# A change to a kernel

A Trainium2 kernel in raw Bass. Each change is traced through the code before it is run; then its result is given, and at the end why.

## The inputs

The reference program's inputs, by name, type and shape:

~~~text
x: float32 [6250, 128]
src: int32 [200000]
dst: int32 [200000]
edge_attr_3: float32 [200000, 3]
edge_type_50: int32 [200000]
edge_weight: float32 [200000]
L0_gnn_bases: float32 [4, 128, 128]
L0_gnn_comps: float32 [50, 4]
L0_gnn_alpha: float32 [50, 1]
L1_gnn_W_up0: float32 [32, 32]
L1_gnn_W_up1: float32 [32, 32]
L1_gnn_mlp_w0: float32 [8, 64]
L1_gnn_mlp_b0: float32 [64]
L1_gnn_mlp_w1: float32 [64, 64]
L1_gnn_mlp_b1: float32 [64]
L1_gnn_mlp_w2: float32 [64, 128]
L1_gnn_mlp_b2: float32 [128]
L1_gnn_W_out0: float32 [64, 32]
L1_gnn_W_out1: float32 [64, 32]
~~~

## The kernel

This version passes the check below. Parts that the changes do not touch are left out, as marked.

~~~python
import numpy as np
import concourse.bass as bass
import concourse.mybir as mybir
from contextlib import ExitStack
F32, BF16, I32 = mybir.dt.float32, mybir.dt.bfloat16, mybir.dt.int32
ALU = mybir.AluOpType
ACT = mybir.ActivationFunctionType
AXX = mybir.AxisListType.X
P = 128
D = 128
NODES = 6250
NT = -(-NODES // P) + 1
NPAD = NT * P
EDGES = 200000
TPS = 4
RING = 8
GROUPS = 16
TILES = 1568
PASSES = TILES // (TPS * RING)
STEPS = TILES // TPS
BLOCKS = 13
COLS = BLOCKS * P
WIN = P // 4
LEAD = 8
QUARTER = STEPS // 4
STEP_EDGES = TPS * P
ACCS = 2 * TPS
SLOTS = 5
FIRST = 6
EARLY = 8
PAD_NODE = NODES
NB = 4
NREL = 50
CENTERS = 8
HID = 64
MUL = 32
GSLOT = 4
GSLOT0 = 2
CHUNK = 16
NCH = TILES // CHUNK
ADD_LEAD = 2
EPS = 1e-5
DB = 5
SQ3 = 3.0 ** 0.5
def build(nc, a, out):
    ctx = ExitStack()
    with ctx:
        def sb(name, shape, dt=F32):
            return ctx.enter_context(nc.sbuf_tensor(name, shape, dt))
        def ps(name, shape, dt=F32):
            return ctx.enter_context(nc.psum_tensor(name, shape, dt))
        def sem(name):
            return ctx.enter_context(nc.semaphore(name))
        def dram(name, shape):
            return nc.dram_tensor(name, shape, F32, kind="Internal").ap()
        ytab = dram("ytab", [NPAD, NB * D])
        xtab = dram("xtab", [NPAD, D])
# ... lines 58 to 61 left out
        arena = sb("arena", [P, 12800])
        emb = arena
        rows_i = arena[:, 0:BLOCKS * 5 * P].bitcast(I32)
        src_rows = rows_i[:, 0:BLOCKS * P].rearrange("q (j e) -> q j e", j=BLOCKS)
        dst_rows = rows_i[:, BLOCKS * P:2 * BLOCKS * P].rearrange("q (j e) -> q j e", j=BLOCKS)
        attr_rows = arena[:, 2 * BLOCKS * P:5 * BLOCKS * P].rearrange("q (j e) -> q j e", j=BLOCKS)
        TY0 = BLOCKS * 5 * P
        typ = arena[0:64, TY0:TY0 + 2 * CHUNK * P].bitcast(I32).rearrange("q (b e) -> q b e", b=2)
        accin = arena[:, 0:2 * ACCS * DB * D].rearrange("p (b r x) -> p b r x", b=2, r=ACCS)
        coef_mem = sb("coef_mem", [P, COLS * NB])
        coef = coef_mem[:, :].rearrange("p (t b) -> p t b", b=NB)
        mid = coef_mem[:, 0:2 * TPS * 2 * D].rearrange("p (s i x) -> p s i x", s=2, i=TPS)
        M0 = 2 * TPS * 2 * D
        hid0 = coef_mem[:, M0:M0 + 256]
        hid1 = coef_mem[:, M0 + 256:M0 + 512]
# ... lines 77 to 81 left out
        gat1 = gmem[:, 0:GSLOT * TPS * D].rearrange("p (s i x) -> p s i x", s=GSLOT, i=TPS)
        OH = 2 * CHUNK * P
# ... lines 84 to 99 left out
        above = coef_mem[:, M0 + 1664:M0 + 1920]
# ... lines 101 to 146 left out
        bank = [ps(f"bank{i}", [P, 512]) for i in range(8)]
# ... lines 148 to 170 left out
        h_done, h_turned, hT_out, node_mm, node_ev = (sem(k) for k in ("h_done", "h_turned", "hT_out", "node_mm", "node_ev"))
        st_tab = [sem(f"st_tab{n}") for n in range(SLOTS)]
        ld_acc = [sem("ld_acc0"), sem("ld_acc1")]
        acc_used, x_done = sem("acc_used"), sem("x_done")
# ... lines 175 to 178 left out
        emb_ld, emb_ld2, emb_b, emb_v, emb_a, emb_ok = (sem(k) for k in ("emb_ld", "emb_ld2", "emb_b", "emb_v", "emb_a", "emb_ok"))
# ... lines 180 to 184 left out
        COUNTS = {
# ... lines 186 to 190 left out
        K = {}
# ... lines 192 to 194 left out
        added = {"f0": added0, "g0": added0, "f1": added1, "g1": added1}
        got0, got1 = [sem(f"got0_{i}") for i in range(GSLOT0)], [sem(f"got1_{i}") for i in range(GSLOT)]
        got = {"g0": got0, "f1": got1, "g1": got1}
        win_in = [sem(f"win_in{i}") for i in range(TPS)]
        mids_own = [sem(f"mids_own{n}") for n in range(4)]
        MORE = {"pe": [chunk_mm, node_mm, rows_turned, h_turned, fold_t, fold_mm, coef_mm], "act": [hT_out, node_ev, coef_out, fold_c, emb_a, emb_ok, rows_kept],
                "dve": [x_done, acc_used, hots, typ_hots, emb_b, emb_v, sliced, unit_ok], "pool": [], "sp": []}
        def start(eng, who):
            for k, v in COUNTS.items():
                for n in v.get(who, "").split():
                    eng.sem_inc(K[f"f{k}"][n], LEAD)
            for s in MORE[who]:
                eng.sem_inc(s, LEAD)
            if who == "sp":
                for s in st_tab:
                    eng.sem_inc(s, 16 * LEAD)
        def steps(j, n):
            return j * RING + (n + LEAD)
        def hold(eng):
            eng.wait_ge(padded, 1)
        def window_flag(eng):
            eng.wait_ge(flag_ok, 1)
            return eng.value_load(flags[0:1, 0:1], min_val=0, max_val=8)
# ... lines 218 to 222 left out
        TYPES = CHUNK * P
        LASTTYPES = EDGES - (NCH - 1) * TYPES
        @block.sync
        def _(sp):
# ... lines 227 to 246 left out
            for q in range(GROUPS // 2):
                for h in range(2):
                    r = 2 * CENTERS * q + CENTERS * h
                    sp.dma_start(w_m0[r:r + CENTERS, q, HID * h:HID * (h + 1)], a["L1_gnn_mlp_w0"]).then_inc(ld_w0, 16)
            for h in range(2):
                r = slice(HID * h, HID * (h + 1))
# ... lines 253 to 260 left out
            for acc, w in [(x, D) for x in acc0] + [(acc1, 2 * D)]:
                k = NPAD * w // P // 800
                sp.dma_start(acc.rearrange("(p r) d -> p (r d)", p=P).rearrange("p (k x) -> p k x", k=k),
                             zero[:, :].unsqueeze(1).to_broadcast([P, k, 800])).then_inc(zeroed, 16)
            def types(b, e0, n=TYPES):
                sp.dma_start(typ[:, b, 0:n], a["edge_type_50"].rearrange("(o e) -> o e", o=1)[:, bass.ds(e0, n)].to_broadcast([64, n])).then_inc(ld_typ[b], 16)
            types(0, 0)
            types(1, TYPES)
            def tables(tab, w):
                with sp.Fori(0, NT // (2 * SLOTS)) as t:
                    for m in range(2 * SLOTS):
                        sp.wait_ge(node_ev, t * (2 * SLOTS) + (m + 1 + LEAD))
                        sp.dma_start(tab[bass.ds(t * (2 * SLOTS * P) + m * P, P), :], node_out[:, m % SLOTS, 0:w]).then_inc(st_tab[m % SLOTS], 16)
            tables(ytab, NB * D)
            flag = window_flag(sp)
            for b in range(SLOTS):
                sp.wait_ge(st_tab[b], 16 * (NT // SLOTS + LEAD))
            rows = ytab.rearrange("n (b d) -> (n b) d", b=NB)
            with sp.If(flag == 0):
                F = K["f0"]
                def window(j, q):
                    node = sp.value_load(base_row[0:1, bass.ds(j * RING + q, 1)], min_val=0, max_val=PAD_NODE)
                    sp.wait_ge(F["summed"], steps(j, q - TPS + 1))
                    sp.dma_start(win[:, q % TPS, :], rows[bass.ds(node * NB, P), :]).then_inc(win_in[q % TPS], 16)
                def one_pass(j, loads):
                    for q in range(RING):
                        window(j, q)
                        if q % 4 == 3 and q // 4 < len(loads):
                            b = q // 4
                            sp.wait_ge(F["hot_ok"], steps(j, q + 1))
                            types(b, *loads[b])
                with sp.Fori(0, PASSES - 2) as j:
                    one_pass(j, [(j * (2 * TYPES) + 2 * TYPES, TYPES), (j * (2 * TYPES) + 3 * TYPES, TYPES)])
                one_pass(PASSES - 2, [((NCH - 2) * TYPES, TYPES), ((NCH - 1) * TYPES, LASTTYPES)])
                one_pass(PASSES - 1, [(0, TYPES)])
                sp.wait_ge(F["hot_ok"], STEPS + 2 + LEAD)
                for i in range(ACCS):
                    sp.wait_ge(added["f0"][i], 16 * (STEPS // 2 + ADD_LEAD))
            with sp.Else():
                with sp.Fori(1, NCH // 2 - 1) as c:
                    for b in range(2):
                        sp.wait_ge(typ_hots, c * 2 + (b - 1 + LEAD))
                        types(b, c * (2 * TYPES) + b * TYPES)
                sp.wait_ge(typ_hots, NCH - 3 + LEAD)
# ... lines 305 to 308 left out
                for i in range(ACCS):
                    sp.wait_ge(added["g0"][i], 16 * (STEPS // 2 + ADD_LEAD))
            sp.sem_inc(layer_done[0], 1)
            def bring(k, b):
                for r in range(ACCS):
                    sp.dma_start(accin[:, b, r, :].rearrange("p (t d) -> p t d", t=DB),
                                 acc0[r][bass.ds(k * (DB * P), DB * P), :].rearrange("(t p) d -> p t d", p=P)).then_inc(ld_acc[b], 16)
            def store_block(k, b):
                for m in range(DB):
                    sp.wait_ge(node_ev, k * DB + (NT + m + 1 + LEAD))
                    sp.dma_start(xtab[bass.ds(k * (DB * P) + m * P, P), :], node_out[:, m, 0:D]).then_inc(st_tab[m], 16)
            def bring_next(k, b):
                sp.wait_ge(acc_used, k + (LEAD - 1))
                bring(k, b)
            BLK = NT // DB
# ... lines 324 to 326 left out
            with sp.Fori(0, BLK // 2 - 2) as k:
                for b in range(2):
                    bring_next(k * 2 + (b + 3), 1 - b)
                    store_block(k * 2 + b, b)
            bring_next(BLK - 1, 1)
            store_block(BLK - 4, 0)
            def emb_rows(c, m):
                r = 2 * CENTERS * (m // 2 * 4 + c) + CENTERS * (m % 2)
                return slice(r, r + CENTERS)
            def weights(p0, p1, done):
                for g in range(GROUPS):
                    c, m = g // 4, g % 4
                    e0, n = c * QUARTER * STEP_EDGES, min(p1, PASSES - (c == 3))
                    w = a["edge_weight"][e0 + p0 * 1024:e0 + n * 1024].rearrange("(j m e) -> m j e", m=4, e=256)
                    sp.dma_start(emb[emb_rows(c, m), p0 * 256:n * 256].rearrange("p (j e) -> p j e", e=256),
                                 w[m:m + 1].to_broadcast([CENTERS, n - p0, 256])).then_inc(done, 16)
            sp.wait_ge(acc_used, NT // DB + LEAD)
            weights(0, EARLY, emb_ld)
            for k in range(BLK - 3, BLK):
                store_block(k, k % 2)
            weights(EARLY, PASSES, emb_ld2)
            for m in range(2):
                e0 = EDGES // 1024 * 1024 + m * 256
                n = min(256, EDGES - e0)
                sp.dma_start(emb[emb_rows(3, m), (PASSES - 1) * 256:(PASSES - 1) * 256 + n],
                             a["edge_weight"].rearrange("(o e) -> o e", o=1)[:, e0:e0 + n].to_broadcast([CENTERS, n])).then_inc(emb_ld2, 16)
            with sp.If(flag == 0):
                sp.wait_ge(added["f1"][0], 16 * (QUARTER + ADD_LEAD))
                sp.wait_ge(K["f1"]["w_mm"], STEPS + 2 + LEAD)
            with sp.Else():
                sp.wait_ge(added["g1"][0], 16 * (TILES + ADD_LEAD))
                sp.wait_ge(K["g1"]["w_mm"], STEPS + 1 + LEAD)
            sp.sem_inc(layer_done[1], 1)
            for k in range(NT // DB):
# ... lines 361 to 370 left out
        def _(pool):
            start(pool, "pool")
            IX = bass.IndirectOffsetOnAxis
            def gather(k, tab, gat, slots, j, s):
                pool.wait_ge(K[k]["staged"], steps(j, s + 1))
                pool.sem_inc(K[k]["let_go"], 1)
                for i in range(TPS):
                    pool.indirect_dma_start(gat[:, s % slots, i, :], None, tab, IX(ap=gidx[:, s % RING, i:i + 1], axis=0)).then_inc(got[k][s % slots], 16)
            def add_step(k, j, q):
                S = K[k]
                pool.wait_ge(S["sidx_ok"], steps(j, q + 1))
                pool.wait_ge(S["sum_ok"], steps(j, q + 1))
                for i in range(TPS):
                    n = q % 2 * TPS + i
                    pool.wait_ge(added[k][n], j * (16 * RING // 2) + 16 * (q // 2 + ADD_LEAD))
                    pool.sem_inc(S["out_free" if i == TPS - 1 else "let_go"], 1)
                    pool.indirect_dma_start(acc0[n], IX(ap=sidx[:, q % TPS, i:i + 1], axis=0),
                                            sum_out0[:, q % TPS, i, :], None, compute_op=ALU.add).then_inc(added[k][n], 16)
            done = [0]
            def link(ins):
                done[0] += 1
                ins.then_inc(pool_own, 1)
                pool.wait_ge(pool_own, done[0])
            G_ = nc.gpsimd
# ... lines 395 to 404 left out
            pool.wait_ge(ld_w, 16 * 21)
            pool.wait_ge(ld_w0, 16 * GROUPS)
            link(G_.tensor_scalar(w_up[:, :], w_up[:, :], MUL ** -0.5, None, ALU.mult))
            link(G_.tensor_scalar(w_m0[:, :, :], w_m0[:, :, :], CENTERS ** 0.5, None, ALU.mult))
# ... lines 409 to 421 left out
            pool.wait_ge(wprep, 1)
            pool.wait_ge(zeroed, 16 * (ACCS + 1))
            for acc, s in zip(acc0 + [acc1], added0 + added1):
                for n in range(ADD_LEAD):
                    r = (NT - 1) * P + n * WIN
                    pool.dma_start(acc[r:r + WIN, 0:D], zero[0:WIN, 0:D]).then_inc(s, 16)
            flag = window_flag(pool)
            with pool.If(flag == 0):
                with pool.Fori(0, PASSES) as j:
                    for q in range(RING):
                        add_step("f0", j, q)
            with pool.Else():
                G = K["g0"]
                for b in range(SLOTS):
                    pool.wait_ge(st_tab[b], 16 * (NT // SLOTS + LEAD))
                pool.wait_ge(layer_in, 1)
                for s in range(GSLOT0 - 1):
                    gather("g0", ytab, gat0, GSLOT0, 0, s)
# ... lines 440 to 444 left out
                for n in range(GSLOT0):
                    pool.wait_ge(got["g0"][n], 16 * TPS * (STEPS // GSLOT0 + (n < GSLOT0 - 1)))
            pool.sem_inc(pool_done[0], 1)
            for b in range(SLOTS):
                pool.wait_ge(st_tab[b], 16 * (2 * (NT // SLOTS) + LEAD))
            with pool.If(flag == 0):
                F = K["f1"]
                for s in range(GSLOT - 1):
                    gather("f1", xtab, gat1, GSLOT, 0, s)
                with pool.Fori(0, PASSES) as j:
                    for q in range(RING):
                        pool.wait_ge(F["mids_ok"], steps(j, q))
                        gather("f1", xtab, gat1, GSLOT, j, q + GSLOT - 1)
                        if q % 4 == 3:
                            h = q // 4
                            pool.wait_ge(F["sum_ok"], j * 2 + (h + 1 + LEAD))
                            pool.wait_ge(added["f1"][0], j * 32 + 16 * (h + ADD_LEAD))
                            pool.sem_inc(F["let_go"], 1)
                            pool.indirect_dma_start(acc1, IX(ap=fidx[:, h:h + 1], axis=0), sum_out[:, h, 0, :], None,
                                                    compute_op=ALU.add).then_inc(added["f1"][0], 16)
                for n in range(GSLOT):
                    pool.wait_ge(got["f1"][n], 16 * TPS * (STEPS // GSLOT + (n < GSLOT - 1)))
            with pool.Else():
                G = K["g1"]
                for s in range(GSLOT - 1):
                    gather("g1", xtab, gat1, GSLOT, 0, s)
                with pool.Fori(0, PASSES) as j:
                    for q in range(RING):
# ... lines 473 to 476 left out
                        for i in range(TPS):
                            pool.wait_ge(added["g1"][0], j * (16 * RING * TPS) + 16 * (q * TPS + i + ADD_LEAD))
                            pool.sem_inc(G["let_go"], 1)
                            pool.indirect_dma_start(acc1, IX(ap=sidx[:, q % TPS, i:i + 1], axis=0), sum_out[:, q % 2, i, :], None,
                                                    compute_op=ALU.add).then_inc(added["g1"][0], 16)
                        pool.wait_ge(added["g1"][0], j * (16 * RING * TPS) + 16 * ((q + 1) * TPS + ADD_LEAD))
                        pool.sem_inc(G["out_free"], 1)
                for n in range(GSLOT):
                    pool.wait_ge(got["g1"][n], 16 * TPS * (STEPS // GSLOT + (n < GSLOT - 1)))
            pool.sem_inc(pool_done[1], 1)
        @block.scalar
        def _(act):
            start(act, "act")
            C = nc.scalar.copy
# ... lines 491 to 497 left out
            def roots(v, n):
                act.wait_ge(vec_done, n)
                nc.scalar.activation(v, v, ACT.Sqrt).then_inc(root_done, 1)
# ... lines 501 to 520 left out
            def node_rows(base, w):
                def scales(k, b):
                    r = slice(b * DB, (b + 1) * DB)
                    act.wait_ge(blk_var, k + 1)
                    nc.scalar.activation(rstd[:, r], rstd[:, r], ACT.Sqrt).then_inc(blk_root, 1)
                    hold(act)
                    act.wait_ge(blk_ok, k + 1)
                def norm(t, m):
                    n, i = t * (2 * SLOTS) + m, m % (2 * DB)
                    if m % DB == 0:
                        scales(t * 2 + m // DB, m // DB % 2)
                    hold(act)
                    act.wait_ge(h_turned, n + (LEAD - 1))
                    nc.scalar.activation(hrow[:, m % 2, :], xn[:, bass.ds(n, 1), :].rearrange("p o d -> p (o d)"), ACT.Relu,
                                         bias=nbias[:, i:i + 1], scale=rstd[:, i:i + 1]).then_inc(h_done, 1)
                def turned_copy(n, b):
                    act.wait_ge(node_mm, n + (base - 1 + LEAD))
                    act.wait_ge(h_turned, n + (1 + LEAD))
                    C(hrowT[:, b, :], bank[6 + b][:, 0:P]).then_inc(hT_out, 1)
                def evict(t, m):
                    act.wait_ge(node_mm, t * (2 * SLOTS) + (base + m + 1 + LEAD))
                    act.wait_ge(st_tab[m % SLOTS], t * 32 + 16 * (base // SLOTS + m // SLOTS + LEAD))
                    C(node_out[:, m % SLOTS, 0:w], bank[4 + m % 2][:, 0:w]).then_inc(node_ev, 1)
                def three(t, m, ahead=2):
                    if ahead > 1:
                        norm(t, m + 2)
                    if ahead > 0:
                        turned_copy(t * (2 * SLOTS) + (m + 1), 1 - m % 2)
                    evict(t, m)
                norm(0, 0)
                norm(0, 1)
                turned_copy(0, 0)
                with act.Fori(0, NT // (2 * SLOTS) - 1) as t:
                    for m in range(2 * SLOTS):
                        three(t, m)
                for m in range(2 * SLOTS):
                    three(NT // (2 * SLOTS) - 1, m, min(2, 2 * SLOTS - 1 - m))
            def unit_roots(j):
                act.wait_ge(unit_sq, j + 1)
                nc.scalar.activation(ulen[:, :], ulen[:, :], ACT.Sqrt).then_inc(unit_root, 1)
            flag = window_flag(act)
            with act.If(flag == 0):
                F = K["f0"]
# ... lines 564 to 573 left out
            with act.Else():
# ... lines 575 to 580 left out
                G = K["g0"]
                with act.Fori(0, PASSES) as j:
                    for q in range(RING):
                        if q == 4:
                            unit_roots(j)
                        hold(act)
                        act.wait_ge(got["g0"][q % GSLOT0], j * (16 * TPS * RING // GSLOT0) + 16 * TPS * (q // GSLOT0 + 1))
                        for i in range(TPS):
                            for b in range(NB):
                                g = gat0[:, q % GSLOT0, i, b * D:(b + 1) * D]
                                last = nc.scalar.mul(g, g, coef_mem[:, bass.ds(j * (RING * TPS * NB) + (q * TPS + i) * NB + b, 1)])
                        last.then_inc(G["scaled"], 1)
                        act.wait_ge(G["summed"], steps(j, q + 1))
                        act.wait_ge(G["out_free"], steps(j, q - 1))
                        C(sum_out0[:, q % TPS, :, :], bank[q % 2][:, :].rearrange("p (i x) -> p i x", i=TPS)).then_inc(G["sum_ok"], 1)
            act.wait_ge(layer_done[0], 1)
            act.wait_ge(pool_done[0], 1)
            node_rows(NT, D)
            def radial(p):
                w = emb[:, bass.ds(p * 256, 256)]
                hold(act)
                act.wait_ge(emb_v, p + (1 + LEAD))
                nc.scalar.activation(w, w, ACT.Square, bias=pcol[:, 4:5], scale=float(CENTERS - 1)).then_inc(emb_a, 1)
                hold(act)
                act.wait_ge(emb_a, p + (1 + LEAD))
                nc.scalar.activation(w, w, ACT.Exp, scale=-0.5).then_inc(emb_ok, 1)
            def mlp(S, j, n):
                act.wait_ge(S["h0_mm"], steps(j, n))
                nc.scalar.activation(hid0, bank[6][:, 0:256], ACT.Silu, bias=b_m[:, 0:1]).then_inc(S["h0_ok"], 1)
                act.wait_ge(S["h1_mm"], steps(j, n))
                nc.scalar.activation(hid1, bank[6][:, 256:512], ACT.Silu, bias=b_m[:, 1:2]).then_inc(S["h1_ok"], 1)
            with act.If(flag == 0):
                F = K["f1"]
                radial(0)
                mlp(F, 0, 1)
                mlp(F, 0, 2)
                act.wait_ge(added["f1"][0], 16 * ADD_LEAD)
                with act.Fori(0, PASSES) as j:
                    for q in range(RING):
                        if q == 4:
                            radial(j + 1)
                        mlp(F, j, q + 3)
                        if q % 4 == 3:
                            h = q // 4
                            act.wait_ge(F["summed"], steps(j, q + 1))
                            act.wait_ge(added["f1"][0], j * 32 + 16 * (h - 1 + ADD_LEAD))
                            C(sum_out[:, h, 0, :], bank[h][:, 0:2 * D]).then_inc(F["sum_ok"], 1)
            with act.Else():
                G = K["g1"]
                radial(0)
                mlp(G, 0, 1)
                with act.Fori(0, PASSES) as j:
                    for q in range(RING):
                        if q == 4:
                            radial(j + 1)
                        mlp(G, j, q + 2)
# ... lines 637 to 647 left out
        def _(dve):
            start(dve, "dve")
            own = [0]
            def link(ins):
                own[0] += 1
                ins.then_inc(dve_own, 1)
                dve.wait_ge(dve_own, own[0])
            V = nc.vector
# ... lines 656 to 688 left out
            def degree_hots(c0, c1):
                with dve.Fori(c0, c1) as c:
                    for b in range(2):
                        t0 = c * (2 * CHUNK) + b * CHUNK
                        hold(dve)
                        dve.wait_ge(chunk_mm, c * 2 + (b - 1 + LEAD))
                        V.tensor_tensor(lo_hot[:, b, :, :], iota_rep, lo[:, bass.ds(t0, CHUNK)].unsqueeze(1).to_broadcast([P, P, CHUNK]), ALU.is_equal)
                        V.tensor_tensor(hi_hot[:, b, :, :], iota_rep[:, 0:NT, :], hi[:, bass.ds(t0, CHUNK)].unsqueeze(1).to_broadcast([P, NT, CHUNK]),
                                        ALU.is_equal).then_inc(hots, 1)
# ... lines 698 to 716 left out
            V.tensor_scalar(dpos[:, :], bank[2][:, 0:NT], 0.0, None, ALU.is_gt)
            V.tensor_scalar(dinv[:, :], bank[2][:, 0:NT], 1.0, None, ALU.max).then_inc(vec_done, 1)
            dve.wait_ge(root_done, 2)
            link(V.reciprocal(dinv[:, :], dinv[:, :]))
            V.tensor_tensor(dinv[:, :], dinv[:, :], dpos[:, :], ALU.mult).then_inc(scale_done, 1)
            dve.wait_ge(rows_kept, NT + LEAD)
            def slices(t0, t1):
                with dve.Fori(t0, t1) as t:
                    for b in range(2):
                        hold(dve)
                        dve.wait_ge(node_mm, t * 2 + (b - 1 + LEAD))
                        V.tensor_copy(hrowT[:, b, :], hT_all[:, bass.ds(t * (2 * P) + b * P, P)]).then_inc(sliced, 1)
            slices(0, NT // 2 - 5)
            dve.wait_ge(windows_ok, 1)
            MX, MN = ALU.max, ALU.min
# ... lines 732 to 734 left out
            V.tensor_scalar(ext[:, 1:3], ext[:, 1:3], -1.0, None, ALU.mult).then_inc(ext_ok, 1)
            dve.wait_ge(ext_mm, 1)
            link(V.tensor_reduce(ext_t[0:3, 0:1], bank[0][0:3, 0:P], AXX, MX))
            V.tensor_scalar(ext_t[0:3, 1:2], ext_t[0:3, 0:1], pcol[0:3, 6:7], None, ALU.is_gt).then_inc(viol_ok, 1)
            dve.wait_ge(viol_mm, 1)
            V.tensor_copy(flags[0:1, 0:1], bank[1][0:1, 0:1]).then_inc(flag_ok, 1)
            slices(NT // 2 - 5, NT // 2)
            dve.wait_ge(ld_w, 16 * 21)
            link(V.tensor_scalar(table[:, :], table[:, :], alpha[:, 0:1], None, ALU.mult))
            flag = window_flag(dve)
            def unit_squares(j):
                hold(dve)
                dve.wait_ge(unit_ok, j + LEAD)
                v = edge[:, bass.ds(j * (RING * TPS), RING * TPS), 2:5]
                V.tensor_tensor(usq[:, :, :], v, v, ALU.mult).then_inc(unit_own[0], 1)
                dve.wait_ge(unit_own[0], j + 1)
                V.tensor_reduce(ulen[:, :], usq[:, :, :], AXX, ALU.add).then_inc(unit_own[1], 1)
                dve.wait_ge(unit_own[1], j + 1)
                V.tensor_scalar(ulen[:, :], ulen[:, :], 1.3e-35, None, ALU.max).then_inc(unit_sq, 1)
            def unit_vectors(j):
                dve.wait_ge(unit_root, j + 1)
                V.tensor_scalar(ulen[:, :], ulen[:, :], 1e-12, None, ALU.add).then_inc(unit_own[2], 1)
                dve.wait_ge(unit_own[2], j + 1)
                V.reciprocal(ulen[:, :], ulen[:, :]).then_inc(unit_own[3], 1)
                hold(dve)
                dve.wait_ge(unit_own[3], j + 1)
                v = edge[:, bass.ds(j * (RING * TPS), RING * TPS), 2:5]
                V.tensor_tensor(v, v, ulen[:, :].unsqueeze(2).to_broadcast([P, RING * TPS, 3]), ALU.mult).then_inc(unit_ok, 1)
            def same_rows(k, j, q):
                S, L = K[k], int(k[1])
                dve.wait_ge(S["spread"], steps(j, q + 1))
                V.tensor_tensor(same[:, q % 2, :, :], bank[2][:, :].rearrange("p (i x) -> p i x", i=TPS),
                                st_edge[:, q % RING, :, L:L + 1].to_broadcast([P, TPS, P]), ALU.is_equal).then_inc(S["same_ok"], 1)
            def scatter_rows(k, j, q):
                S, L = K[k], int(k[1])
                dve.wait_ge(S["sidx_ok"], steps(j, q))
                dve.wait_ge(S["ranked"], steps(j, q + 1))
                V.tensor_scalar(dupd[:, :], bank[3][:, TPS * (q % 2):TPS * (q % 2) + TPS], pcol[:, 2:3], pcol[:, 3:4], ALU.is_gt, ALU.mult).then_inc(S["tmp_ok"], 1)
                dve.wait_ge(S["tmp_ok"], steps(j, q + 1))
                V.tensor_tensor(sidx[:, q % TPS, :], dupd[:, :], st_edge[:, q % RING, :, L], ALU.max).then_inc(S["sidx_ok"], 1)
            def stage0(k, j, s, rows):
                c0 = j * (RING * TPS) + s * TPS
                last = V.tensor_copy(st_edge[:, s % RING, :, 0:2], edge[:, bass.ds(c0, TPS), 0:2])
                if rows:
                    last = V.tensor_copy(gidx[:, s % RING, :], edge[:, bass.ds(c0, TPS), 1])
                last.then_inc(K[k]["staged"], 1)
            def stage1(k, j, s):
                q = s % RING
                c0 = (j + s // RING) * (2 * TPS) + (q % 4 * QUARTER + q // 4) * TPS
                V.tensor_copy(st_edge[:, q, :, :], edge[:, bass.ds(c0, TPS), :])
                last = V.tensor_copy(gidx[:, q, :], edge[:, bass.ds(c0, TPS), 0])
                last.then_inc(K[k]["staged"], 1)
# ... lines 787 to 808 left out
                V.tensor_tensor(m[:, :, MUL:2 * MUL], w[:, :, 3 * MUL:], vsum[:, :, 1, :], ALU.mult).then_inc(S["mids_ok"], 1)
            with dve.If(flag == 0):
                F = K["f0"]
                def hot(j, s):
                    b = (s // 4) % 2
                    if s % 4 == 0 or isinstance(j, int):
                        dve.wait_ge(ld_typ[b], (j + s // 8) * 16 + 16)
                    dve.wait_ge(F["coef_mm"], steps(j, s - 1))
                    V.tensor_scalar(thot[:, s % 2, :], typ[:, b, (s % 4) * TPS * P:(s % 4 + 1) * TPS * P], pcol[0:64, 0:1], None, ALU.is_equal).then_inc(F["hot_ok"], 1)
                def near_rows(j, s):
                    V.tensor_tensor(near[:, s % 2, :, :], iota[:, 0:WIN].unsqueeze(1).to_broadcast([P, TPS, WIN]),
                                    edge[:, bass.ds(j * (RING * TPS) + s * TPS, TPS), 5:6].to_broadcast([P, TPS, WIN]), ALU.is_equal).then_inc(F["near_ok"], 1)
                def edge_weights(j, s):
                    dve.wait_ge(F["near_ok"], steps(j, s + 1))
                    dve.wait_ge(F["coef_mm"], steps(j, s + 1))
                    cf = bank[6 + s % 2][:, 0:TPS * NB].rearrange("p (i b) -> p i b", b=NB)
                    V.tensor_tensor(wedge[:, s % 2, :, :].rearrange("p i (n b) -> p i n b", b=NB),
                                    near[:, s % 2, :, :].unsqueeze(3).to_broadcast([P, TPS, WIN, NB]),
                                    cf.unsqueeze(2).to_broadcast([P, TPS, WIN, NB]), ALU.mult).then_inc(F["le_ok"], 1)
# ... lines 828 to 851 left out
            with dve.Else():
                G = K["g0"]
# ... lines 854 to 873 left out
                        hold(dve)
                        dve.wait_ge(G["summed"], steps(j, q))
                        stage0("g0", j, q + GSLOT0, True)
                        same_rows("g0", j, q + 1)
                        dve.wait_ge(G["out_free"], steps(j, q))
                        scatter_rows("g0", j, q + 1)
            dve.wait_ge(layer_done[0], 1)
            dve.wait_ge(unit_ok, PASSES + LEAD)
            with dve.Fori(0, NT // DB // 2) as k:
                for b in range(2):
                    kk = k * 2 + b
                    dve.wait_ge(ld_acc[b], k * (16 * ACCS) + 16 * ACCS)
                    w = accin[:, b, :, :]
                    for n, half in enumerate((4, 2, 1)):
                        V.tensor_tensor(w[:, 0:half, :], w[:, 0:half, :], w[:, half:2 * half, :], ALU.add).then_inc(blk[n], 1)
                        dve.wait_ge(blk[n], kk + 1)
                    w3 = w[:, 0, :].rearrange("p (t d) -> p t d", t=DB)
                    V.tensor_tensor(w3, w3, dinv[:, bass.ds(kk * DB, DB)].unsqueeze(2).to_broadcast([P, DB, D]), ALU.mult).then_inc(blk[3], 1)
                    dve.wait_ge(blk[3], kk + 1)
                    xb = xn[:, bass.ds(kk * DB, DB), :]
                    V.tensor_tensor(xb, xb, w3, ALU.add).then_inc(acc_used, 1)
                    dve.wait_ge(acc_used, kk + (1 + LEAD))
                    dve.sem_inc(carried, 1)
                    r = slice(b * DB, (b + 1) * DB)
# ... lines 898 to 906 left out
                    dve.wait_ge(blk[6], kk + 1)
                    V.scalar_tensor_tensor(var[:, r], gap[:, r], D / 4.0, var[:, r], ALU.mult, ALU.add).then_inc(blk[7], 1)
                    dve.wait_ge(blk[7], kk + 1)
                    dve.wait_ge(h_turned, kk * DB + (LEAD - DB))
                    V.tensor_scalar(rstd[:, r], var[:, r], 1.0 / D, EPS, ALU.mult, ALU.add).then_inc(blk_var, 1)
                    dve.wait_ge(blk_root, kk + 1)
                    V.reciprocal(rstd[:, r], rstd[:, r]).then_inc(blk[8], 1)
                    dve.wait_ge(blk[8], kk + 1)
                    V.scalar_tensor_tensor(nbias[:, r], mean[:, r], -0.5, rstd[:, r], ALU.mult, ALU.mult).then_inc(blk_ok, 1)
            dve.wait_ge(blk_ok, NT // DB)
            def bounded(p):
                w = emb[:, bass.ds(p * 256, 256)]
                V.tensor_scalar(above, w, 1.0, 1e9, ALU.is_gt, ALU.mult)
                hold(dve)
                V.tensor_scalar(w, w, 0.0, 1.0, ALU.max, ALU.min).then_inc(emb_b, 1)
                hold(dve)
                dve.wait_ge(emb_b, p + (1 + LEAD))
                V.tensor_tensor(w, w, above, ALU.add).then_inc(emb_v, 1)
            dve.wait_ge(emb_ld, 16 * GROUPS)
            bounded(0)
            with dve.If(flag == 0):
                F = K["f1"]
                def near_rows1(j, s):
                    dve.wait_ge(F["staged"], steps(j, s + 1))
                    V.tensor_tensor(near1[:, s % 2, :, :], iota[:, 0:WIN].unsqueeze(1).to_broadcast([P, TPS, WIN]),
                                    st_edge[:, s % RING, :, 5:6].to_broadcast([P, TPS, WIN]), ALU.is_equal).then_inc(F["near_ok"], 1)
                for s in range(GSLOT):
                    stage1("f1", 0, s)
                near_rows1(0, 0)
                dve.wait_ge(added["f1"][0], 16 * ADD_LEAD)
                with dve.Fori(0, PASSES) as j:
                    for q in range(RING):
                        if q == 2:
                            dve.wait_ge(emb_ld2, 16 * (GROUPS + 2))
                            bounded(j + 1)
                        hold(dve)
                        dve.wait_ge(F["summed"], steps(j, q - 1))
                        dve.wait_ge(F["mids_ok"], steps(j, q))
                        stage1("f1", j, q + GSLOT)
                        if q % 4 == 0:
                            h = q // 4
                            hold(dve)
                            dve.wait_ge(added["f1"][0], j * 32 + 16 * (h - 1 + ADD_LEAD))
                            V.tensor_copy(fidx[:, h:h + 1], fidx_all[:, bass.ds(j * 2 + h, 1)])
                        mids("f1", j, q)
                        dve.wait_ge(F["summed"], steps(j, q))
                        near_rows1(j, q + 1)
            with dve.Else():
                G = K["g1"]
# ... lines 956 to 978 left out
        def _(pe):
            start(pe, "pe")
            T = nc.tensor
# ... lines 982 to 1000 left out
            def turn_row(n):
                pe.wait_ge(rows_done, n + 1)
                pe.wait_ge(rows_kept, n + LEAD)
                T.transpose(bank[6][:, 0:P], hrow[:, 0, :], ident[:, :]).then_inc(rows_turned, 1)
            T.matmul(bank[2][:, 0:NT], zero_b[:, :], zero_b[:, 0:NT], start=True, stop=False)
            def degree_chunk(c, b):
                pe.wait_ge(hots, c * 2 + (b + 1 + LEAD))
                for i in range(CHUNK):
                    last = T.matmul(bank[2][:, 0:NT], lo_hot[:, b, :, i], hi_hot[:, b, :, i], start=False, stop=False)
                last.then_inc(chunk_mm, 1)
# ... lines 1011 to 1019 left out
            def node_product(base, weights, w, extra=None):
                def turn(n, b):
                    pe.wait_ge(h_done, n + 1)
                    pe.wait_ge(hT_out, n + (LEAD - 1))
                    T.transpose(bank[6 + b][:, 0:P], hrow[:, b, :], ident[:, :]).then_inc(h_turned, 1)
                def prod(n, b):
                    pe.wait_ge(hT_out, n + (1 + LEAD))
                    pe.wait_ge(node_ev, n + (base - 1 + LEAD))
                    T.matmul(bank[4 + b][:, 0:w], hrowT[:, b, :], weights, start=True, stop=True).then_inc(node_mm, 1)
                for b in range(2):
                    turn(b, b)
                with pe.Fori(0, NT // 2 - 1) as t:
                    for b in range(2):
                        prod(t * 2 + b, b)
                        turn(t * 2 + (b + 2), b)
                for b in range(2):
                    prod(NT - 2 + b, b)
            pe.wait_ge(ld_w, 16 * 21)
            def products(t0, t1):
                with pe.Fori(t0, t1) as t:
                    for b in range(2):
                        pe.wait_ge(sliced, t * 2 + (b + 1 + LEAD))
                        pe.wait_ge(node_ev, t * 2 + (b - 1 + LEAD))
                        T.matmul(bank[4 + b][:, :], hrowT[:, b, :], bases[:, :, :].rearrange("p b d -> p (b d)"), start=True, stop=True).then_inc(node_mm, 1)
# ... lines 1044 to 1051 left out
            def spread(k, j, q):
                S, L = K[k], int(k[1])
                pe.wait_ge(S["staged"], steps(j, q + 1))
                pe.wait_ge(S["same_ok"], steps(j, q))
                for i in range(TPS):
                    last = T.transpose(bank[2][:, i * P:(i + 1) * P], st_edge[:, q % RING, i, L:L + 1].to_broadcast([P, P]), ident[:, :])
                last.then_inc(S["spread"], 1)
            def rank(k, j, q):
                S = K[k]
                pe.wait_ge(S["same_ok"], steps(j, q + 1))
                pe.wait_ge(S["sidx_ok"], steps(j, q - 1))
                for i in range(TPS):
                    last = T.matmul(bank[3][:, TPS * (q % 2) + i:TPS * (q % 2) + i + 1], same[:, q % 2, i, :], pcol[:, 1:2], start=True, stop=True)
                last.then_inc(S["ranked"], 1)
            with pe.If(flag == 0):
                F = K["f0"]
                def coefs(j, q):
                    pe.wait_ge(F["hot_ok"], steps(j, q + 1))
                    pe.wait_ge(F["le_ok"], steps(j, q - 1))
                    for i in range(TPS):
                        last = T.matmul(bank[6 + q % 2][:, NB * i:NB * (i + 1)], thot[:, q % 2, i * P:(i + 1) * P], table[:, :], start=True, stop=True)
                    last.then_inc(F["coef_mm"], 1)
# ... lines 1074 to 1094 left out
            with pe.Else():
                G = K["g0"]
# ... lines 1097 to 1114 left out
                            for b in range(NB):
                                last = T.matmul(bank[q % 2][:, i * D:(i + 1) * D], same[:, q % 2, i, :], gat0[:, q % GSLOT0, i, b * D:(b + 1) * D],
                                                start=(b == 0), stop=(b == NB - 1))
                        last.then_inc(G["summed"], 1)
            pe.wait_ge(wprep, 1)
            node_product(NT, w_up[:, :], D)
            def mlp(k, j, q, between=lambda h: None):
                S = K[k]
                if q % RING == 0:
                    pe.wait_ge(emb_ok, j + (q // RING + 1 + LEAD))
                pe.wait_ge(S["h1_ok"], steps(j, q))
                T.matmul(bank[6][:, 0:256], w_m0[:, q % RING, :], emb[:, bass.ds((j + q // RING) * 256, 256)], start=True, stop=True).then_inc(S["h0_mm"], 1)
                pe.wait_ge(S["mids_ok"], steps(j, q - 1))
                T.matmul(bank[4 + q % 2][:, :], ones_b[0:65, :], b2_parts[0:65, :, :].rearrange("o i d -> o (i d)"), start=True, stop=False)
                between(0)
                pe.wait_ge(S["h0_ok"], steps(j, q + 1))
                T.matmul(bank[6][:, 256:512], w_m1[:, :], hid0, start=True, stop=True).then_inc(S["h1_mm"], 1)
                between(1)
            def mlp_out(k, j, q):
                S = K[k]
                wb = bank[4 + q % 2]
                pe.wait_ge(S["h1_ok"], steps(j, q + 1))
                for i in range(TPS):
                    last = T.matmul(wb[:, i * P:(i + 1) * P], hid1[:, (i % 2) * P:(i % 2 + 1) * P], w_m2[:, i // 2, :], start=False, stop=(i == TPS - 1))
                last.then_inc(S["w_mm"], 1)
            with pe.If(flag == 0):
                F = K["f1"]
                def window_sums(j, q, h):
                    if h == 0:
                        pe.wait_ge(F["near_ok"], steps(j, q + 1))
                        pe.wait_ge(F["mids_ok"], steps(j, q + 1))
                        if q % 4 == 0:
                            pe.wait_ge(F["sum_ok"], j * 2 + (q // 4 - 1 + LEAD))
                    c = q % 4
                    for i in (2 * h, 2 * h + 1):
                        last = T.matmul(bank[q // 4][WIN * c:WIN * (c + 1), 0:2 * D], near1[:, q % 2, i, :], mid[:, q % 2, i, :],
                                        start=(i == 0), stop=(i == TPS - 1))
                    if h:
                        last.then_inc(F["summed"], 1)
# ... lines 1154 to 1160 left out
            with pe.Else():
                G = K["g1"]
# ... lines 1163 to 1172 left out
                        pe.wait_ge(G["mids_ok"], steps(j, q + 1))
# ... lines 1174 to 1177 left out
            def turn(k, b, t):
                n = k * (2 * DB) + (b * DB + t)
                m = (b * DB + t) % 2
                if t == 0:
                    pe.wait_ge(ld_fold[b], k * 16 + 16)
                pe.wait_ge(fold_c, n + (LEAD - 1))
                for h in range(2):
                    last = T.transpose(bank[6 + m][:, h * P:(h + 1) * P], fold_in[:, b, t, h * P:(h + 1) * P], ident[:, :])
                last.then_inc(fold_t, 1)
            def prod(k, b, t):
                n = k * (2 * DB) + (b * DB + t)
                m = (b * DB + t) % 2
                pe.wait_ge(fold_c, n + (LEAD + 1))
                pe.wait_ge(x_done, n + (LEAD - 1))
                for h in range(2):
                    last = T.matmul(bank[4 + m][:, 0:D], tT[:, m, h * P:(h + 1) * P], w_o[:, h, :], start=(h == 0), stop=(h == 1))
                last.then_inc(fold_mm, 1)
# ... lines 1195 to 1201 left out
INPUTS = ("x", "src", "dst", "edge_attr_3", "edge_type_50", "edge_weight", "L0_gnn_bases", "L0_gnn_comps",
          "L0_gnn_alpha", "L1_gnn_W_up0", "L1_gnn_W_up1", "L1_gnn_mlp_w0", "L1_gnn_mlp_b0", "L1_gnn_mlp_w1",
          "L1_gnn_mlp_b1", "L1_gnn_mlp_w2", "L1_gnn_mlp_b2", "L1_gnn_W_out0", "L1_gnn_W_out1")
def constants():
    p = np.arange(P)
    pcol = np.zeros((P, 8), np.float32)
    pcol[:, 0] = p
    pcol[:, 1] = 2.0 ** (63 - p)
    pcol[:, 2] = 2.5 * 2.0 ** (63 - p)
    pcol[:, 3] = (NT - 1) * P + p
    pcol[:, 4] = -(p % CENTERS)
    pcol[:, 5] = p % WIN
    pcol[0:3, 6] = [WIN - 1, 0, -WIN]
    return {"c_ident": np.eye(P, dtype=np.float32), "c_iota": np.tile(p.astype(np.float32), (P, 1)), "c_pcol": pcol}
def kernel(**inputs):
    import concourse.bacc as bacc
    from concourse.bass_utils import run_bass_kernel_spmd
    nc = bacc.Bacc("TRN2", target_bir_lowering=False, num_devices=1)
    arrays = {n: np.ascontiguousarray(inputs[n]) for n in INPUTS} | constants()
    aps = {n: nc.dram_tensor(f"in_{n}", v.shape, mybir.dt.from_np(v.dtype), kind="ExternalInput").ap() for n, v in arrays.items()}
    out = nc.dram_tensor("out", [NODES, D], F32, kind="ExternalOutput").ap()
    build(nc, aps, out)
    r = run_bass_kernel_spmd(nc, [{f"in_{n}": v for n, v in arrays.items()}], core_ids=[0])
    return r.results[0]["out"]
~~~

## The check

Each version is built for the chip and then run in the instruction-level simulator with its race detector on. The run must end, and the outputs must be finite and agree with the reference within bounds. A version can fail by a data race, a semaphore race, a deadlock, NaN or inf, wrong values, a read of memory that it has not written, or a refusal by the build. The simulator fills memory that was never written with NaN and refuses most reads of bytes that still belong to an earlier tile.

## Change 1, to the kernel above

~~~diff
--- before.py
+++ after.py
@@ -67,7 +67,7 @@
         attr_rows = arena[:, 2 * BLOCKS * P:5 * BLOCKS * P].rearrange("q (j e) -> q j e", j=BLOCKS)
         TY0 = BLOCKS * 5 * P
         typ = arena[0:64, TY0:TY0 + 2 * CHUNK * P].bitcast(I32).rearrange("q (b e) -> q b e", b=2)
-        accin = arena[:, 0:2 * ACCS * DB * D].rearrange("p (b r x) -> p b r x", b=2, r=ACCS)
+        accin = arena[:, EARLY * 256 + 512:EARLY * 256 + 512 + 2 * ACCS * DB * D].rearrange("p (b r x) -> p b r x", b=2, r=ACCS)
         coef_mem = sb("coef_mem", [P, COLS * NB])
         coef = coef_mem[:, :].rearrange("p (t b) -> p t b", b=NB)
         mid = coef_mem[:, 0:2 * TPS * 2 * D].rearrange("p (s i x) -> p s i x", s=2, i=TPS)
@@ -272,6 +272,17 @@
                         sp.wait_ge(node_ev, t * (2 * SLOTS) + (m + 1 + LEAD))
                         sp.dma_start(tab[bass.ds(t * (2 * SLOTS * P) + m * P, P), :], node_out[:, m % SLOTS, 0:w]).then_inc(st_tab[m % SLOTS], 16)
             tables(ytab, NB * D)
+            def emb_rows(c, m):
+                r = 2 * CENTERS * (m // 2 * 4 + c) + CENTERS * (m % 2)
+                return slice(r, r + CENTERS)
+            def weights(p0, p1, done):
+                for g in range(GROUPS):
+                    c, m = g // 4, g % 4
+                    e0, n = c * QUARTER * STEP_EDGES, min(p1, PASSES - (c == 3))
+                    w = a["edge_weight"][e0 + p0 * 1024:e0 + n * 1024].rearrange("(j m e) -> m j e", m=4, e=256)
+                    sp.dma_start(emb[emb_rows(c, m), p0 * 256:n * 256].rearrange("p (j e) -> p j e", e=256),
+                                 w[m:m + 1].to_broadcast([CENTERS, n - p0, 256])).then_inc(done, 16)
+            weights(0, EARLY, emb_ld)
             flag = window_flag(sp)
             for b in range(SLOTS):
                 sp.wait_ge(st_tab[b], 16 * (NT // SLOTS + LEAD))
@@ -295,7 +306,7 @@
                 one_pass(PASSES - 1, [(0, TYPES)])
                 sp.wait_ge(F["hot_ok"], STEPS + 2 + LEAD)
                 for i in range(ACCS):
-                    sp.wait_ge(added["f0"][i], 16 * (STEPS // 2 + ADD_LEAD))
+                    sp.wait_ge(added["f0"][i], 16 * (STEPS // 2 + ADD_LEAD - i // TPS))
             with sp.Else():
                 with sp.Fori(1, NCH // 2 - 1) as c:
                     for b in range(2):
@@ -330,20 +341,9 @@
                     store_block(k * 2 + b, b)
             bring_next(BLK - 1, 1)
             store_block(BLK - 4, 0)
-            def emb_rows(c, m):
-                r = 2 * CENTERS * (m // 2 * 4 + c) + CENTERS * (m % 2)
-                return slice(r, r + CENTERS)
-            def weights(p0, p1, done):
-                for g in range(GROUPS):
-                    c, m = g // 4, g % 4
-                    e0, n = c * QUARTER * STEP_EDGES, min(p1, PASSES - (c == 3))
-                    w = a["edge_weight"][e0 + p0 * 1024:e0 + n * 1024].rearrange("(j m e) -> m j e", m=4, e=256)
-                    sp.dma_start(emb[emb_rows(c, m), p0 * 256:n * 256].rearrange("p (j e) -> p j e", e=256),
-                                 w[m:m + 1].to_broadcast([CENTERS, n - p0, 256])).then_inc(done, 16)
-            sp.wait_ge(acc_used, NT // DB + LEAD)
-            weights(0, EARLY, emb_ld)
             for k in range(BLK - 3, BLK):
                 store_block(k, k % 2)
+            sp.wait_ge(acc_used, NT // DB + LEAD)
             weights(EARLY, PASSES, emb_ld2)
             for m in range(2):
                 e0 = EDGES // 1024 * 1024 + m * 256
@@ -427,9 +427,11 @@
                     pool.dma_start(acc[r:r + WIN, 0:D], zero[0:WIN, 0:D]).then_inc(s, 16)
             flag = window_flag(pool)
             with pool.If(flag == 0):
-                with pool.Fori(0, PASSES) as j:
+                with pool.Fori(0, PASSES - 1) as j:
                     for q in range(RING):
                         add_step("f0", j, q)
+                for q in range(RING - 1):
+                    add_step("f0", PASSES - 1, q)
             with pool.Else():
                 G = K["g0"]
                 for b in range(SLOTS):
@@ -449,12 +451,11 @@
                 pool.wait_ge(st_tab[b], 16 * (2 * (NT // SLOTS) + LEAD))
             with pool.If(flag == 0):
                 F = K["f1"]
-                for s in range(GSLOT - 1):
-                    gather("f1", xtab, gat1, GSLOT, 0, s)
-                with pool.Fori(0, PASSES) as j:
-                    for q in range(RING):
-                        pool.wait_ge(F["mids_ok"], steps(j, q))
-                        gather("f1", xtab, gat1, GSLOT, j, q + GSLOT - 1)
+                def one_pass(j, last):
+                    for q in range(RING):
+                        if not last or q + GSLOT - 1 < RING:
+                            pool.wait_ge(F["mids_ok"], steps(j, q))
+                            gather("f1", xtab, gat1, GSLOT, j, q + GSLOT - 1)
                         if q % 4 == 3:
                             h = q // 4
                             pool.wait_ge(F["sum_ok"], j * 2 + (h + 1 + LEAD))
@@ -462,8 +463,11 @@
                             pool.sem_inc(F["let_go"], 1)
                             pool.indirect_dma_start(acc1, IX(ap=fidx[:, h:h + 1], axis=0), sum_out[:, h, 0, :], None,
                                                     compute_op=ALU.add).then_inc(added["f1"][0], 16)
-                for n in range(GSLOT):
-                    pool.wait_ge(got["f1"][n], 16 * TPS * (STEPS // GSLOT + (n < GSLOT - 1)))
+                for s in range(GSLOT - 1):
+                    gather("f1", xtab, gat1, GSLOT, 0, s)
+                with pool.Fori(0, PASSES - 1) as j:
+                    one_pass(j, False)
+                one_pass(PASSES - 1, True)
             with pool.Else():
                 G = K["g1"]
                 for s in range(GSLOT - 1):
@@ -595,7 +599,6 @@
                         C(sum_out0[:, q % TPS, :, :], bank[q % 2][:, :].rearrange("p (i x) -> p i x", i=TPS)).then_inc(G["sum_ok"], 1)
             act.wait_ge(layer_done[0], 1)
             act.wait_ge(pool_done[0], 1)
-            node_rows(NT, D)
             def radial(p):
                 w = emb[:, bass.ds(p * 256, 256)]
                 hold(act)
@@ -604,6 +607,8 @@
                 hold(act)
                 act.wait_ge(emb_a, p + (1 + LEAD))
                 nc.scalar.activation(w, w, ACT.Exp, scale=-0.5).then_inc(emb_ok, 1)
+            radial(0)
+            node_rows(NT, D)
             def mlp(S, j, n):
                 act.wait_ge(S["h0_mm"], steps(j, n))
                 nc.scalar.activation(hid0, bank[6][:, 0:256], ACT.Silu, bias=b_m[:, 0:1]).then_inc(S["h0_ok"], 1)
@@ -611,7 +616,6 @@
                 nc.scalar.activation(hid1, bank[6][:, 256:512], ACT.Silu, bias=b_m[:, 1:2]).then_inc(S["h1_ok"], 1)
             with act.If(flag == 0):
                 F = K["f1"]
-                radial(0)
                 mlp(F, 0, 1)
                 mlp(F, 0, 2)
                 act.wait_ge(added["f1"][0], 16 * ADD_LEAD)
@@ -627,7 +631,6 @@
                             C(sum_out[:, h, 0, :], bank[h][:, 0:2 * D]).then_inc(F["sum_ok"], 1)
             with act.Else():
                 G = K["g1"]
-                radial(0)
                 mlp(G, 0, 1)
                 with act.Fori(0, PASSES) as j:
                     for q in range(RING):
@@ -738,10 +741,10 @@
             V.tensor_scalar(ext_t[0:3, 1:2], ext_t[0:3, 0:1], pcol[0:3, 6:7], None, ALU.is_gt).then_inc(viol_ok, 1)
             dve.wait_ge(viol_mm, 1)
             V.tensor_copy(flags[0:1, 0:1], bank[1][0:1, 0:1]).then_inc(flag_ok, 1)
-            slices(NT // 2 - 5, NT // 2)
             dve.wait_ge(ld_w, 16 * 21)
             link(V.tensor_scalar(table[:, :], table[:, :], alpha[:, 0:1], None, ALU.mult))
             flag = window_flag(dve)
+            slices(NT // 2 - 5, NT // 2)
             def unit_squares(j):
                 hold(dve)
                 dve.wait_ge(unit_ok, j + LEAD)
@@ -877,6 +880,16 @@
                         same_rows("g0", j, q + 1)
                         dve.wait_ge(G["out_free"], steps(j, q))
                         scatter_rows("g0", j, q + 1)
+            def bounded(p):
+                w = emb[:, bass.ds(p * 256, 256)]
+                V.tensor_scalar(above, w, 1.0, 1e9, ALU.is_gt, ALU.mult)
+                hold(dve)
+                V.tensor_scalar(w, w, 0.0, 1.0, ALU.max, ALU.min).then_inc(emb_b, 1)
+                hold(dve)
+                dve.wait_ge(emb_b, p + (1 + LEAD))
+                V.tensor_tensor(w, w, above, ALU.add).then_inc(emb_v, 1)
+            dve.wait_ge(emb_ld, 16 * GROUPS)
+            bounded(0)
             dve.wait_ge(layer_done[0], 1)
             dve.wait_ge(unit_ok, PASSES + LEAD)
             with dve.Fori(0, NT // DB // 2) as k:
@@ -914,16 +927,6 @@
                     dve.wait_ge(blk[8], kk + 1)
                     V.scalar_tensor_tensor(nbias[:, r], mean[:, r], -0.5, rstd[:, r], ALU.mult, ALU.mult).then_inc(blk_ok, 1)
             dve.wait_ge(blk_ok, NT // DB)
-            def bounded(p):
-                w = emb[:, bass.ds(p * 256, 256)]
-                V.tensor_scalar(above, w, 1.0, 1e9, ALU.is_gt, ALU.mult)
-                hold(dve)
-                V.tensor_scalar(w, w, 0.0, 1.0, ALU.max, ALU.min).then_inc(emb_b, 1)
-                hold(dve)
-                dve.wait_ge(emb_b, p + (1 + LEAD))
-                V.tensor_tensor(w, w, above, ALU.add).then_inc(emb_v, 1)
-            dve.wait_ge(emb_ld, 16 * GROUPS)
-            bounded(0)
             with dve.If(flag == 0):
                 F = K["f1"]
                 def near_rows1(j, s):
@@ -1118,6 +1121,7 @@
                         last.then_inc(G["summed"], 1)
             pe.wait_ge(wprep, 1)
             node_product(NT, w_up[:, :], D)
+            pe.wait_ge(node_ev, 2 * NT + LEAD)
             def mlp(k, j, q, between=lambda h: None):
                 S = K[k]
                 if q % RING == 0:
~~~

### Trace

1. The diff, hunk by hunk.
 - `accin` moves from arena columns 0..10240 to 2560..12800.
 - SP: `emb_rows`/`weights` are defined earlier, and `weights(0, EARLY, emb_ld)` runs right after `tables(ytab, ...)`.
 - SP: the final f0 waits on `added["f0"][i]` drop by `i // TPS`.
 - SP: the late `weights(0, ...)` goes, and the `acc_used` wait moves below the last three `store_block`s.
 - Pool f0: step 391 is no longer added.
 - Pool f1: the last pass stops gathering past step 391, and the closing `got` waits go.
 - ACT: `radial(0)` moves before `node_rows(NT, D)`.
 - DVE: the last `slices` move below `window_flag`.
 - DVE: `bounded(0)` moves before the `layer_done[0]` wait.
 - PE: a new `pe.wait_ge(node_ev, 2 * NT + LEAD)`.

2. Sizes. NT = 49 + 1 = 50. `accin` holds 2·8·5·128 = 10240 columns, so it spans 2560..12800 and ends exactly at the arena's 12800. `typ` is 8320..12416 on partitions 0..63. The early weights cover columns 0..2048. Weights and `accin` are disjoint, with 512 columns between.

3. Does `accin` land on a live `typ`? `bring` writes it after SP has passed the layer-0 block. In f0, SP waits `hot_ok` at STEPS+2+LEAD, so hots 0..393 have been built. The last extra load, `types(0,0)`, is consumed by hots 392 and 393, which wait on `ld_typ`. Half b=1 was last read at hot 391. Both halves are therefore finished. The g0 tail wait is partly left out. Whether an unseen name aliases columns 10240..12800 during the node blocks cannot be read here; `weights(EARLY, ...)` fills that range later, after the same blocks.

4. Do the early weights overwrite `src_rows` (0..1664) or `dst_rows` (1664..3328) too soon? SP issues them after `tables`, whose last wait is `node_ev` 50+LEAD. Row 49's eviction needs its `node_mm`, which needs `sliced`, which DVE increments after `viol_mm` and `flag_ok`. DVE's edge preparation and the window test stand before that in its stream. The exact readers of the rows are left out, but the window flag depends on indices already taken from them. Nothing printed reads the rows later.

5. DVE `slices` after `window_flag`. The flag needs only DVE's own `flags` copy, and `ld_w` comes from loads. Neither depends on rows 40..49 being sliced. In particular `ext_mm` and `viol_mm` already had to arrive before those slices in the old order. No cycle arises.

6. Is f0's step 391 really padding? Edges fill 200000/512 = 390.6 steps, and f0 reads tiles in order (`c0` as in `types`), so step 390 is the last with real edges and 391 is all padding, which goes to rows from 6250 up.
 Pool now does 48·8 + 7 = 391 steps. Even steps number 196 and odd steps 195. SP asks for 196+2 for i = 0..3 and 195+2 for i = 4..7. The counts agree.

7. `out_free` now ends at LEAD+391 = 399. The printed g0 pattern for DVE at (48,7) waits `steps(48,7)` = 391+8 = 399, and ACT waits `steps(48,6)` = 398. The f0 forms are left out; if they follow this pattern they are just satisfied. The `acc0` rows skipped were zeroed, so block sums stay finite.

8. What did the dropped add order besides DRAM? It made `layer_done[0]` follow ACT's copy of step 391 and PE's sums for it. Now SP may start `bring` while PE finishes step 391. `bring` writes only the arena, and PE's printed operands for that step are `thot`, `win`, `wedge` and the like, not `typ`. PE's `node_product` and ACT's `node_rows` stand after their own f0 code. Pool's layer-1 gathers wait on `st_tab`, which follow `node_ev`, hence PE's node products. The order holds along that chain.

9. Pool f1. Prologue gathers 0..2; passes 0..47 gather up to step 48·8 − 1 + 3 = 386; the last pass gathers q = 0..4, steps 387..391. Total 3+384+5 = 392 = STEPS. The skipped `mids_ok` waits belonged to the skipped gathers. Adds still run at q = 3 and 7, 98 in all, which matches `QUARTER + ADD_LEAD` in SP.
 Can a gather still be in flight at the end? Each real step's rows feed `mids`, whose `got` wait is left out; `mids_ok` leads to `summed`, `sum_ok`, then the last `added`. SP's wait on that add closes it on the printed chain.

10. DVE `bounded(0)`. It waits `emb_ld` at 16·16 = 256, and SP issues sixteen DMAs at 16 each before any flag branch. `emb_rows` covers eight partitions per group, all 128 together, and 8 passes give 2048 columns; for c = 3, n = min(8, 48) = 8. All 256 columns read are written.
 Its scratch `above` is `coef_mem` 3712..3968. In g0, ACT reads those columns at passes 29 and 30 (128 columns per pass). DVE's last g0 trip waits `summed` at `steps(48,7)`, far past them. Whether an f0 buffer shares those columns is left out.

11. ACT `radial(0)`. It waits `emb_v` 1+LEAD, incremented by `bounded(0)`, which does not depend on ACT's node work. It writes emb columns 0..256, outside `accin`. No loop is formed. Later `bounded(j+1)` still waits `emb_ld2`, and `emb_b`/`emb_a` counts keep their sequence 0, 1, 2.

12. PE layer 1. `emb_ok` used to imply that ACT's `node_rows` had ended; now it arrives before. Would PE then write bank 4, 5 or 6 under ACT's evictions? The PSUM page of the Trainium skill makes a PE write and an ACT read in one bank and quadrant a hardware error. The new wait needs `node_ev` = 108: LEAD 8, 50 layer-0 evictions, 50 layer-1 evictions. That covers `bank[4 + m % 2]`; bank 6 copies come earlier in ACT's stream than the last evict. The total is reachable because `node_product` has issued all 50 products before the wait.

13. The `acc_used` wait of 10+8 after the last `store_block`s: those stores wait `node_ev`, which follows the blocks, so the late weights stay after every read of `accin`. Weights for passes 8..49 then overwrite 2048..12800, which no one reads before `emb_ld2`.

14. Weighing. Every printed count agrees: adds, gathers, `node_ev`, `emb_ld`. The riskiest new access is PE's first MLP matmul into bank 6 and bank 4, closed by `pe.wait_ge(node_ev, 2 * NT + LEAD)`. Next is the early write to arena 0..2048, closed by the `node_ev` wait in `tables`. The remaining doubt is unseen aliases of `above` and of the arena's upper columns, which would show as a data race. The forecast is a pass.

Verdict before the run: it passes the check (chance of passing: 77 in 100).

### Result

The version passed the check.

## Why change 1 passed

A near version failed with a data race:

~~~text
PsumBankConflict: PSUM bank conflict (core 0): Activation READ(bank4) and the earlier PE WRITE(bank4) both use PSUM bank 4, partitions 0-31, and nothing orders them: the earlier instruction is PE instruction #9700 and engine Activation is only synchronized with PE instructions through #9697.
Prior Instruction I-7508 :  PE Matmult wait:S[mids_ok_l1]>=7 out=[dt.float32@bank4_set:[[512, 128], [1, 512]]] in=[dt.bfloat16@b2_parts_set:[[512, 65], [1, 512]], dt.bfloat16@ones_b_set:[[128, 65], [1, 128]]] start_tensor_calc=True stop_tensor_calc=False tile_size=(128, 128) tile_position=(0, 0) 
[cut]
~~~

From that version to this one:

~~~diff
--- before.py
+++ after.py
@@ -1122,4 +1122,5 @@
             pe.wait_ge(wprep, 1)
             node_product(NT, w_up[:, :], D)
+            pe.wait_ge(node_ev, 2 * NT + LEAD)
             def mlp(k, j, q, between=lambda h: None):
                 S = K[k]
~~~

The weak place is ACT's move of `radial(0)` ahead of `node_rows(NT, D)`. Formerly `emb_ok` came after all of ACT's node work, so PE's `pe.wait_ge(emb_ok, ...)` also meant that the evictions had ended. Now `emb_ok` can arrive first.

PE's first MLP step then writes `bank[6]` and `bank[4]`. Bank 6 is already ordered: `prod(48, 0)` waits on `hT_out`, after ACT's last copy from it. The bank 4 matmul waits only `mids_ok` at `steps(0, -1)` = 7, a value below LEAD. ACT's `evict` of row 48 reads bank 4.

`pe.wait_ge(node_ev, 2 * NT + LEAD)` demands 108 = 8 + 50 + 50, so all evictions are done. It is reachable because PE has already issued all 50 products.

The near version differs by that line alone. Its message names a PE write of bank 4 with `wait:S[mids_ok_l1]>=7` and an unordered Activation read. #9697 is likely row 48's product, #9700 the bias matmul.

The rule, from the message and the PSUM skill page: two engines touching one bank and quadrant need an order. The page calls it a hardware error on the chip; no chip run is shown. Bank 5 comes after PE's `h0_ok` wait, which ACT meets only after `node_rows`.

The trace in hindsight. Step 12 decided it: it saw what `emb_ok` had implied and closed it with the new wait, recounted at 108.

Step 13 is false in "Weights for passes 8..49 then overwrite 2048..12800": n is at most PASSES = 49, so passes 8..48 and columns 2048..12544. Step 3 repeats it in "fills that range later" for 10240..12800; the last 256 columns are not filled by `weights`.

Steps 3, 4, 7, 8, 9 and 10 rested partly on left-out lines (the g0 tail, the readers of the index rows, f0's waits, PE's f0 sums, the `got` wait in `mids`, aliases of `above`). Step 8 lists `win` and `wedge` among PE's printed operands, but PE's printed f0 code, `coefs`, reads only `thot` and `table`. The pass settles those doubts for the simulated branch only; which branch ran is not printed.

To carry over. When work is moved ahead of other work on an engine, check what its completion semaphore had implied for consumers, above all PSUM banks that another engine then rewrites; here a wait on the evictions' own semaphore replaced it.
